# A change to a kernel

A Trainium2 kernel in raw Bass. Each change is traced through the code before it is run; then its result is given, and at the end why.

## The inputs

From the reference program:

~~~python
kernel_name = 'mk_prb_d2_jaxref_r8_61ae59'
~~~

The reference program's inputs, by name, type and shape:

~~~text
L0_attn_x: float32 [4, 512, 128]
L0_attn_down_w: float32 [128, 256]
L0_attn_down_b: float32 [256]
L0_attn_up_w: float32 [256, 128]
L0_attn_up_b: float32 [128]
L0_attn_wq: float32 [256, 256]
L0_attn_wk: float32 [256, 256]
L0_attn_wv: float32 [256, 256]
L0_attn_wo: float32 [256, 256]
L0_attn_W1: float32 [2, 128, 128]
L0_attn_b1: float32 [2, 1, 128]
L0_attn_ttt_ln_w: float32 [2, 128]
L0_attn_ttt_ln_b: float32 [2, 128]
L0_attn_lr_w: float32 [2, 1, 256]
L0_attn_lr_b: float32 [2]
L0_attn_tok_idx: float32 [16]
L0_attn_post_w: float32 [256]
L0_attn_post_b: float32 [256]
L0_attn_ln_w: float32 [256]
L0_attn_ln_b: float32 [256]
L0_ffn_cn_w1: float32 [128, 128]
L0_ffn_cn_b1: float32 [128]
L0_ffn_cn_w2: float32 [128, 64]
L0_ffn_cn_b2: float32 [64]
L0_ffn_cn_w3: float32 [64, 32]
L0_ffn_cn_b3: float32 [32]
L0_ffn_cn_w4: float32 [32, 1]
L0_ffn_cn_b4: float32 [1]
L0_ffn_gc_w1: float32 [128, 64]
L0_ffn_gc_b1: float32 [64]
L0_ffn_gc_w2: float32 [64, 32]
L0_ffn_gc_b2: float32 [32]
L0_ffn_gc_w3: float32 [32, 1]
L0_ffn_gc_b3: float32 [1]
L0_ffn_adaptive_range: float32 [1]
L1_attn_W_x: float32 [256, 128]
L1_attn_b_x: float32 [256]
L1_attn_W_g: float32 [256, 128]
L1_attn_b_g: float32 [256]
L1_attn_conv_w: float32 [256, 1, 3]
L1_attn_conv_b: float32 [256]
L1_attn_A_raw: float32 [256, 16]
L1_attn_B_ssm: float32 [256, 16]
L1_attn_C_ssm: float32 [256, 16]
L1_attn_W_dt: float32 [256, 128]
L1_attn_b_dt: float32 [256]
L1_attn_W_out: float32 [128, 256]
L1_attn_b_out: float32 [128]
L1_attn_ln_g: float32 [128]
L1_attn_ln_b: float32 [128]
L1_ffn_gate_w: float32 [128, 8]
L1_ffn_w1: float32 [8, 128, 64]
L1_ffn_b1: float32 [8, 64]
L1_ffn_w2: float32 [8, 64, 128]
L1_ffn_b2: float32 [8, 128]
~~~

## The kernel

This version passes the check below. Parts that the changes do not touch are left out, as marked.

~~~python
import math
from contextlib import ExitStack
import concourse.bass as bass
import numpy as np
from concourse import mybir
F32 = mybir.dt.float32
U32 = mybir.dt.uint32
ACT = mybir.ActivationFunctionType
ALU = mybir.AluOpType
AX = mybir.AxisListType.X
P = 128
B, L, D = 4, 512, 128
# ... lines 13 to 15 left out
H, F, K = 2, 128, 16
HD = H * F
STEPS = L // K
RING = 4
RC = 3 * F + 1
BW = 3 * K
NG = 32
# ... lines 23 to 27 left out
CONSTS = [("ident", P), ("twist", P), ("tri", P), ("blk", P), ("inv", P), ("head", 2), ("expo", 1),
# ... lines 29 to 36 left out
def constants():
# ... lines 38 to 44 left out
    put("ident", p == q)
    tw = np.zeros((P, P))
    for dst, src, sign in ((0, 2, 1), (1, 3, -1), (2, 0, -1), (3, 1, 1)):
        for i in range(32):
            tw[32 * src + i, 32 * dst + i] = sign
# ... lines 50 to 66 left out
class Chain:
    def __init__(self, eng, sem):
        self.eng, self.sem, self.n = eng, sem, 0
    def mark(self, ins):
        self.n += 1
        ins.then_inc(self.sem, 1)
    def link(self, ins):
        self.mark(ins)
        self.eng.wait_ge(self.sem, self.n)
def build(nc, a, const, out):
    ctx = ExitStack()
    with ctx, nc.allow_non_contiguous_dma(reason="bias columns and token regrouping"):
        at, ncol = constant_columns()
        taken = set()
        def unique(name):
            while name in taken:
                name += "_"
            taken.add(name)
            return name
        def sb(name, shape, dt=F32, c=ctx):
            return c.enter_context(nc.sbuf_tensor(unique(name), shape, dt))
        def sem(name, c=ctx):
            return c.enter_context(nc.semaphore(unique(name)))
        bank = [ctx.enter_context(nc.psum_tensor(f"bank{i}", [P, 512], F32)) for i in range(8)]
        cst = sb("cst", [P, ncol])
        def con(name, rows=P):
            lo, hi = at[name]
            return cst[0:rows, lo:hi]
# ... lines 95 to 105 left out
        m0 = ScanSetup(m1, sem)
# ... lines 107 to 120 left out
class ScanSetup:
    def __init__(self, m1, sem):
        rooms = [[m1.win[:].rearrange("p n q -> p (n q)"), 0], [m1.wst[:].rearrange("p n q -> p (n q)"), 0]]
        def lend(room, *shape, rows=P):
            n = math.prod(shape)
            view, lo = rooms[room]
            rooms[room][1] = lo + n
            assert lo + n <= NG * P
            v = view[0:rows, lo:lo + n]
            if len(shape) == 2:
                v = v.rearrange("p (x y) -> p x y", x=shape[0])
            elif len(shape) == 3:
                v = v.rearrange("p (x y z) -> p x y z", x=shape[0], y=shape[1])
            return v
        self.w_sb = lend(0, 2, B * H + 1, F)
        self.rows = lend(0, RING, RC)
        self.kqt = lend(1, RING, 2, B * BW)
# ... lines 138 to 144 stand in the diff
        self.rows_in = [sem(f"rows_in{p}") for p in range(RING)]
        self.stored = [sem(f"rows_stored{p}") for p in range(2)]
def layer0_in(nc, a, const, out, g):
    sb, sem, con, bank = g["sb"], g["sem"], g["con"], g["bank"]
    cst, xt, ffnT, rows_d = g["cst"], g["xt"], g["ffnT"], g["rows_d"]
    wo, wo_bias, up = g["wo"], g["wo_bias"], g["up"]
    with ExitStack() as c:
        xnT = sb("xnT", [P, TOK], c=c)
# ... lines 153 to 159 left out
        m0 = g["m0"]
# ... lines 161 to 184 left out
        def load(eng, group, dst, src):
            eng.dma_start(dst, src).then_inc(group, 16)
            loads[group] += 16
        col = lambda v, n: v.rearrange("(k p) -> p k", k=n)
        with ExitStack() as c1:
# ... lines 190 to 195 left out
            stored = m0.stored
# ... lines 197 to 205 left out
            mean = sb("mean", [P, B], c=c1)
# ... lines 207 to 218 left out
            narrow = lambda pair: bank[4 + pair]
# ... lines 220 to 222 left out
            def scan_constants(ch, dve):
                dve.wait_ge(bias_mm, 3)
                ch.mark(nc.vector.tensor_copy(m0.gr[:], bank[5][:, 0:F]))
                ch.mark(nc.vector.tensor_copy(m0.gbr[:], bank[5][:, F:2 * F]))
                nc.vector.tensor_copy(m0.b1r[:], bank[5][:, 2 * F:3 * F]).then_inc(biases_read, 1)
                ch.link(nc.vector.tensor_tensor(m0.ti[:], con("inv")[:, 0:K], m0.tok[:], ALU.add))
                ch.link(nc.vector.tensor_scalar(m0.ti[:], m0.ti[:], 0.0, None, ALU.max))
                ch.mark(nc.vector.tensor_tensor(m0.tim[:].rearrange("p (n k) -> p n k", k=K),
                                                con("tri").rearrange("p (n k) -> p n k", k=K),
                                                m0.ti[:, None, :].broadcast_to([P, P // K, K]), ALU.mult))
                ch.mark(nc.vector.tensor_scalar(m0.blkt[:], con("blk"), m0.ti[:, K - 1:K], None, ALU.mult))
                ch.mark(nc.vector.tensor_scalar(m0.headt[:], con("head"), m0.ti[:, K - 1:K], None, ALU.mult))
                ch.mark(nc.vector.tensor_reduce(m0.wmean[:], m0.w0[:], AX, ALU.add))
                dve.wait_ge(biases_read, 5)
                ch.mark(nc.vector.tensor_reduce(m0.bmean[:], m0.b1r[:], AX, ALU.add))
                ch.link(nc.vector.tensor_scalar(m0.grf[:], m0.gr[:], 0.5 / F, None, ALU.mult))
                ch.mark(nc.vector.tensor_scalar(m0.wmean[:], m0.wmean[:], 1.0 / F, None, ALU.mult))
                ch.mark(nc.vector.tensor_scalar(m0.bmean[:], m0.bmean[:], 1.0 / F, None, ALU.mult))
                ch.mark(nc.vector.tensor_tensor(m0.g2[:], m0.grf[:], m0.gr[:], ALU.mult))
                ch.link(nc.vector.tensor_tensor(m0.ggb[:], m0.grf[:], m0.gbr[:], ALU.mult))
                for h in range(H):
                    ch.mark(nc.vector.tensor_scalar(m0.w0c[:, h, :], m0.w0[:, h, :], m0.wmean[:, h:h + 1], None, ALU.subtract))
                ch.link(nc.vector.tensor_scalar(m0.bias0[:], m0.b1r[:], m0.bmean[:, 0:1], None, ALU.subtract))
                dve.sem_inc(biases_read, 1)
            with nc.Block() as block:
                @block.sync
                def _(sp):
# ... lines 250 to 263 left out
                    for dst, name in ((post_w, "post_w"), (post_b, "post_b"), (ln_w, "ln_w"), (ln_b, "ln_b")):
                        load(sp, late_in, dst[:], col(a["L0_attn_" + name], 2))
                    load(sp, late_in, upb_raw[:], a["L0_attn_up_b"].rearrange("(d o) -> d o", o=1))
                    for dst, name in ((cw1, "cn_w1"), (cw2, "cn_w2"), (gw1, "gc_w1"), (gw2, "gc_w2"), (gw3, "gc_w3")):
                        load(sp, late_in, dst[:], a["L0_ffn_" + name])
# ... lines 269 to 274 left out
                    for dst, name in ((cb1, "cn_b1"), (gb1, "gc_b1"), (gb2, "gc_b2")):
                        load(sp, late_in, dst[:], a["L0_ffn_" + name].rearrange("(p o) -> p o", o=1))
                    for dst, name in ((cb4, "cn_b4"), (gb3, "gc_b3"), (arange, "adaptive_range")):
                        load(sp, late_in, dst[:], a["L0_ffn_" + name].partition_broadcast(P))
                    for n, name in enumerate(("ttt_ln_w", "ttt_ln_b")):
                        sp.dma_start(m0.head_rows[:, n * F:(n + 1) * F], a["L0_attn_" + name]).then_inc(m0.ld, 16)
                    sp.dma_start(m0.head_rows[:, 2 * F:3 * F], a["L0_attn_b1"].rearrange("h o f -> h (o f)")).then_inc(m0.ld, 16)
                    sp.dma_start(m0.tok[:], a["L0_attn_tok_idx"].partition_broadcast(P)).then_inc(m0.ld, 16)
                    sp.dma_start(m0.w0[:], a["L0_attn_W1"].rearrange("h f g -> f h g")).then_inc(m0.ld, 16)
                    for i in range(NT):
# ... lines 285 to 291 left out
                        if i == NT - 2:
                            sp.wait_ge(stored[0], 32 * 7)
                            for t in range(RING):
                                sp.dma_start(m0.rows[:, t, :],
                                             rows_d[t].rearrange("b h j c -> (b h j) c")[:, 0:RC]).then_inc(m0.rows_in[t], 16)
                @block.vector
                def _(dve):
# ... lines 299 to 301 left out
                    for b in range(B):
                        dve.wait_ge(x_in[b], 16)
                        for i in range(b * TPB, (b + 1) * TPB):
                            ch.mark(nc.vector.bn_stats(stats[:, i, :], xt[:, i, :]))
                        dve.wait_ge(v_chain, ch.n)
                        for i in range(b * TPB, (b + 1) * TPB):
# ... lines 308 to 310 left out
                            else:
                                ch.mark(last)
                        dve.wait_ge(stats_done, b + 1)
                    def turned_copy(b):
                        dve.wait_ge(xnT_mm, b + 1)
                        ch.mark(nc.vector.tensor_copy(xnT[:, b * L:(b + 1) * L], bank[4 + b][:, :]))
                        turned_at.append(ch.n)
                    for b in range(B):
# ... lines 319 to 321 left out
                        for i in range(b * TPB, (b + 1) * TPB):
                            nc.vector.tensor_scalar(xn[:, i, :], xt[:, i, :], mv[:, i, 0:1], rstd[:, i:i + 1],
                                                    ALU.subtract, ALU.mult).then_inc(xn_done, 1)
# ... lines 325 to 329 left out
                    for n in range(8):
                        t, m = divmod(n, 2)
                        dve.wait_ge(sig_done, n + 1)
                        if n == 2:
                            dve.wait_ge(proj_in, loads[proj_in])
                            for h in range(H):
                                nc.vector.tensor_tensor(w4[:, :, h, F:2 * F], w4[:, :, h, 0:F],
                                                        wv[:, :, h * F:h * F + F], ALU.subtract).then_inc(w4_done, 1)
                            nc.vector.tensor_scalar(lrb[:], lrb[:], 0.5, None, ALU.mult).then_inc(biases_read, 1)
                        nc.vector.scalar_tensor_tensor(out=hT[:, m, t * 512:(t + 1) * 512], in0=bank[n % 4][:, :],
                                                       scalar=down_b[:, m:m + 1], in1=sig[:, n % 2, :],
                                                       op0=ALU.add, op1=ALU.mult).then_inc(hT_done, 1)
                    ch.link(nc.vector.tensor_reduce(mean[:], xnT[:, :].rearrange("p (b l) -> p b l", b=B), AX, ALU.add))
                    nc.vector.tensor_scalar(mean[:], mean[:], 1.0 / L, None, ALU.mult).then_inc(mean_done, 1)
# ... lines 344 to 348 left out
                    ch.mark(nc.vector.tensor_scalar(beta[:], arange[:], 0.3, None, ALU.mult))
                    dve.wait_ge(bias_mm, 2)
                    ch.mark(nc.vector.tensor_copy(wo_bias, bank[4][0:1, 0:HD]))
                    nc.vector.tensor_tensor(up_bias[:], bank[4][0:D, HD:HD + 1], upb_raw[:], ALU.add).then_inc(biases_read, 1)
                    for k in range(2):
                        ch.mark(nc.vector.tensor_scalar(wo[:, k, :], wo_raw[:, k, :], post_w[:, k:k + 1], None, ALU.mult))
                        ch.mark(nc.vector.tensor_scalar(up[:, k, :], up_raw[:, k, :], ln_w[:, k:k + 1], None, ALU.mult))
# ... lines 356 to 358 left out
                    nc.vector.tensor_scalar(alpha[:], alpha[:], arange[:, 0:1], 0.1, ALU.mult, ALU.add).then_inc(coefs_done, 1)
                    for cyc in range(CYC):
                        for b in range(B):
# ... lines 362 to 372 left out
                            if cyc + 1 < CYC:
                                ins = nc.vector.tensor_tensor(xs[cyc + 1][:, cols(b)], xs[cyc][:, cols(b)], move[:, b % 2, :], ALU.add)
                            else:
                                ins = nc.vector.scalar_tensor_tensor(out=ffnT[:, cols(b)], in0=xs[cyc][:, cols(b)],
# ... lines 377 to 380 left out
                def _(pe):
                    left = units()
# ... lines 383 to 396 left out
                    def head_constants():
                        pe.wait_ge(m0.ld, 80)
# ... lines 399 to 408 left out
                    def second(cyc, b):
                        j, pair = cyc * B + b, b // 2
                        pe.wait_ge(layer_act[0], j + 1)
                        if cyc and b % 2 == 0:
                            pe.wait_ge(layer_act[2], 2 * (cyc - 1) + pair + 1)
                        at = 64 * (b % 2)
                        nc.tensor.matmul(narrow(pair)[at:at + 64, :], cw2[:], h1[:, b, :], start=True, stop=True).then_inc(layer_mm[1], 1)
                    def third(cyc, pair):
                        pe.wait_ge(layer_act[1], 2 * cyc + pair + 1)
                        nc.tensor.matmul(narrow(pair)[64 * pair:64 * pair + 64, :], cw3d[:], h2[:, pair, :], start=True,
# ... lines 419 to 424 left out
                    for b in range(B):
                        pe.wait_ge(xn_done, TPB * (b + 1))
                        for i in range(TPB):
                            mm = nc.tensor.transpose(bank[4 + b][:, i * P:(i + 1) * P], xn[:, b * TPB + i, :], con("ident"))
# ... lines 429 to 456 left out
                    for b in range(B):
# ... lines 458 to 462 left out
                        nc.tensor.matmul(bank[6 + b % 2][:, :], con("twist"), xnT[:, cols(b)], start=True, stop=True).then_inc(twist_mm, 1)
                    pe.wait_ge(mean_done, 1)
                    pe.wait_ge(twisted, 3)
                    nc.tensor.matmul(bank[6][0:64, 0:B], gw1[:], mean[:], start=True, stop=True).then_inc(gc_mm, 1)
# ... lines 467 to 477 left out
                    for cyc in range(CYC):
                        for pair in range(2):
                            third(cyc, pair)
# ... lines 481 to 501 left out
                def _(act):
                    left = units()
# ... lines 504 to 511 left out
                    def fill():
                        rows_of(*next(left))
                    def gelu(dst, src, bias, mm, count, done):
                        act.wait_ge(mm, count)
                        act.activation(dst, src, ACT.Gelu, bias=bias).then_inc(done, 1)
                    def hidden1(cyc, b):
                        gelu(h1[:, b, :], wide(b)[:, :], cb1[:], layer_mm[0], cyc * B + b + 1, layer_act[0])
                    def hidden2(cyc, pair):
                        gelu(h2[:, pair, :], narrow(pair)[:, :], cb2d[:], layer_mm[1], cyc * B + 2 * pair + 2, layer_act[1])
                    def hidden3(cyc, pair):
                        own = slice(64 * pair, 64 * pair + 64)
                        gelu(h3[own, :], narrow(pair)[own, :], cb3d[own, :], layer_mm[2], 2 * cyc + pair + 1, layer_act[2])
# ... lines 524 to 539 left out
                    for b in range(B):
                        act.wait_ge(stats_done, b + 1)
                        s = slice(b * TPB, (b + 1) * TPB)
                        act.activation(std[:, s], mv[:, s, 1], ACT.Sqrt, bias=con("eps5")).then_inc(std_done, 1)
# ... lines 544 to 569 left out
                    for cyc in range(CYC):
                        for pair in range(2):
                            hidden3(cyc, pair)
# ... lines 573 to 578 left out
                        if cyc + 1 < CYC:
                            for pair, (b0, b1) in enumerate(pairs):
# ... lines 581 to 583 left out
                                hidden2(cyc + 1, pair)
# ... lines 585 to 589 left out
                def _(pool):
                    nc.gpsimd.memset(m0.kqt[:], 0.0)
                    pool.wait_ge(biases_read, 6)
                    nc.gpsimd.tensor_copy(m0.w_sb[:, 0, 0:H, :], m0.w0c[:])
                    nc.gpsimd.tensor_copy(m0.w_sb[:, 0, H, :], m0.bias0[:])
                    for b in range(1, B):
                        nc.gpsimd.tensor_copy(m0.w_sb[:, 0, b * H + 1:b * H + 1 + H, :], m0.w0c[:])
                    for cyc in range(CYC):
                        for b in range(B):
# ... lines 599 to 609 left out
                            nc.gpsimd.tensor_tensor(tws[cyc + 1][:, cols(b)], tws[cyc][:, cols(b)], turn[:, b % 2, :],
                                                    ALU.subtract).then_inc(turn_done, 1)
def wait(eng, s, v):
    if not (isinstance(v, int) and v <= 0):
        eng.wait_ge(s, v)
def run_steps(eng, step):
    for t in range(RING):
        step(t, t)
    with eng.Fori(1, STEPS // RING - 1) as lap:
        for p in range(RING):
            step(lap * RING + p, p)
    for p in range(RING):
        step(STEPS - RING + p, p, left=RING - 1 - p)
def ttt(nc, a, g):
    sb, sem, con, bank = g["sb"], g["sem"], g["con"], g["bank"]
    rows_d, attn_d = g["rows_d"], g["attn_d"]
    zbanks, zbar_bank, prep_bank = bank[4:6], bank[6], bank[7]
    R2 = 2 * F
    SLOTS = B * H + 1
    first_slot = lambda b: 0 if b == 0 else b * H + 1
    width = lambda b: 3 if b == 0 else H
    with ExitStack() as c:
# ... lines 632 to 640 stand in the diff
        st, mv, std = sb("zst", [P, 6], c=c), sb("zmv", [P, 2], c=c), sb("zstd", [P, 1], c=c)
        bst, bmv, bstd = sb("bst", [P, 6], c=c), sb("bmv", [P, 2], c=c), sb("bstd", [P, 1], c=c)
        r, rr, r2, brs = (sb(n, [P, 1], c=c) for n in ("zr", "zrr", "zr2", "brs"))
        es, sc = sb("es", [P, 1], c=c), sb("sc", [P, 1], c=c)
        gy, junk, gyr, xh = (sb(n, [P, F], c=c) for n in ("gy", "junk", "gyr", "xh"))
        grad, raw = sb("grad", [P, 2, F], c=c), sb("raw", [P, 2, F], c=c)
# ... lines 647 to 653 stand in the diff
        bst_done, brs_done, gyr_done = (sem(n, c) for n in ("bst_done", "brs_done", "gyr_done"))
        cc_done, xkm_done, xqb_done, ob_done = (sem(n, c) for n in ("cc_done", "xkm_done", "xqb_done", "ob_done"))
        gd_done, xg_done, rr_done = sem("gd_done", c), sem("xg_done", c), sem("rr_done", c)
        v_order, waited = sem("v_order", c), sem("waited", c)
        MARKS = 7
        with nc.Block() as block:
            @block.sync
            def _(sp):
# ... lines 662 to 665 left out
                at = lambda v, t: flat(v[t] if isinstance(t, int) else v[bass.ds(t, 1)])
                def load(s, p):
                    if isinstance(s, int) and s == RING:
                        for parity in range(2):
                            sp.wait_ge(m0.stored[parity], 32 * (NT // 2))
                    for used in (tr_mm, rr_done, xqb_done, xkm_done, gd_done):
                        wait(sp, used, s - RING + 1)
# ... lines 673 to 676 left out
                def step(t, p, left=RING):
                    if left >= RING:
                        load(t + RING, p)
                    if not (isinstance(t, int) and t == 0):
                        store(t - 1, (p - 1) % RING)
                    if 0 < left < TPB:
                        if left == TPB - 1:
                            for parity in range(2):
                                sp.wait_ge(ob_out[parity], 16 * (STEPS - P // K) // 2)
                        g["load_quarter"](sp, TPB - 1 - left)
                run_steps(sp, step)
                store(STEPS - 1, RING - 1)
                for p in range(2):
                    sp.wait_ge(ob_out[p], 16 * STEPS // 2)
            @block.tensor
            def _(pe):
                keys = lambda p: kqt[:, p, 0, :]
                queries = lambda p: kqt[:, p, 1, :]
                dense = lambda v: v.rearrange("f (b k j) -> f b k j", b=B, k=3)[:, :, 0:3:2, :]
# ... lines 696 to 702 stand in the diff
                def grams(s, p, pairs=True):
                    pe.wait_ge(kt_done, s + 1)
                    wait(pe, mask_done, s)
                    mm = nc.tensor.matmul(prep_bank[:, R2:R2 + P], kd[:, p % 2, :], dense(queries(p)), start=True, stop=True)
                    if pairs:
# ... lines 708 to 720 stand in the diff
                                mm = nc.tensor.matmul(dst[32 * b:32 * b + 32, 0:F], v[:, at:at + 2 * K],
                                                      w_sb[:, state, first_slot(b) + h, :], start=False, stop=(h == 1),
                                                      skip_group_check=True)
                    return mm
                def step(t, p, left=RING):
# ... lines 726 to 736 stand in the diff
                                mm = nc.tensor.matmul(bank[b][:, h * F:(h + 1) * F], xkm[own, p % 2, h, :], grad[own, p % 2, :],
# ... lines 738 to 753 stand in the diff
                        mm = nc.tensor.matmul(bank[b][:, h * F:(h + 1) * F], con("ident"), w0c[:, h, :],
                                              start=(h == 0), stop=False, skip_group_check=True)
                    if b == 0:
                        mm = nc.tensor.matmul(bank[0][:, 2 * F:3 * F], con("ident"), bias0[:], start=False, stop=False,
                                              skip_group_check=True)
                    mm.then_inc(upd_mm, 1)
                transposes(0, 0)
# ... lines 761 to 772 stand in the diff
            @block.scalar
            def _(act):
# ... lines 775 to 780 stand in the diff
                    nc.scalar.activation(kd[:, p % 2, :], prep_bank[:, 0:P], ACT.Copy).then_inc(kt_done, 1)
                def copy_state(t, b, state):
                    act.wait_ge(upd_mm, 4 * (t + 1) + b + 1)
                    at, n = first_slot(b), width(b)
                    nc.scalar.activation(w_sb[:, state, at:at + n, :], bank[b][:, 0:n * F].rearrange("f (h g) -> f h g", h=n),
                                         ACT.Copy).then_inc(w_done, 1)
                def z_deviation(s):
                    act.wait_ge(var_done, s + 1)
                    nc.scalar.activation(std[:], mv[:, 1:2], ACT.Sqrt, bias=con("eps6")).then_inc(std_done, 1)
                def zbar_deviation(t):
                    act.wait_ge(bvar_done, t + 1)
                    nc.scalar.activation(bstd[:], bmv[:, 1:2], ACT.Sqrt, bias=con("eps6")).then_inc(bstd_done, 1)
                def scaled(s):
                    act.wait_ge(rr_done, s + 1)
                    act.wait_ge(v_order, MARKS * s + GY)
                    nc.scalar.activation(gyr[:], gy[:], ACT.Copy, scale=rr[:, 0:1]).then_inc(gyr_done, 1)
                def zbar_raw(t, p):
                    act.wait_ge(zbar_mm, t + 1)
                    wait(act, xg_done, 2 * t - 3)
                    nc.scalar.activation(raw[:, p % 2, :], zbar_bank[:, 0:F], ACT.Copy).then_inc(raw_done, 1)
                def step(t, p, left=RING):
                    if not (isinstance(t, int) and t == 0):
                        zbar_deviation(t - 1)
                    if left:
# ... lines 805 to 811 left out
                    if left >= 3:
                        prep(t + 3, (p + 3) % RING)
                nc.scalar.activation(std[:], con("eps6"), ACT.Sqrt)
# ... lines 815 to 822 left out
            def _(pool):
                def prep(s, p):
                    pool.wait_ge(rows_in[p], 4 * s + (16 - 4 * p))
                    wait(pool, cc_done, s)
                    nc.gpsimd.tensor_tensor(gd[:], grf[:], rows[:, p, F:2 * F], ALU.mult).then_inc(gd_done, 1)
                    pool.wait_ge(gd_done, s + 1)
                    wait(pool, grad_done, s - 1)
                    nc.gpsimd.tensor_tensor(cc[:, p % 2, :], gd[:], ggb[:], ALU.add).then_inc(cc_done, 1)
                    wait(pool, ob_done, s - 3)
                    nc.gpsimd.tensor_tensor(xqb[:, p, :], rows[:, p, R2:3 * F], gbr[:], ALU.add).then_inc(xqb_done, 1)
                    wait(pool, upd_mm, 4 * s)
                    nc.gpsimd.tensor_tensor(xkm[:, p % 2, :, :], rows[:, p, 0:F][:, None, :].broadcast_to([P, H, F]),
                                            headt[:, :, None].broadcast_to([P, H, F]), ALU.mult).then_inc(xkm_done, 1)
                def output(t, p):
                    pool.wait_ge(brs_done, t + 1)
                    pool.sem_inc(waited, 1)
                    nc.gpsimd.tensor_scalar(xh[:], raw[:, p % 2, :], bmv[:, 0:1], brs[:, 0:1], ALU.subtract,
                                            ALU.mult).then_inc(xg_done, 1)
                    pool.wait_ge(xg_done, 2 * t + 1)
                    wait(pool, ob_done, t)
# ... lines 843 to 845 left out
                    wait(pool, ob_out[p % 2], 8 * t - 8 * (p % 2))
                    nc.gpsimd.tensor_tensor(ob[:, p % 2, :], xg[:], xqb[:, p, :], ALU.add).then_inc(ob_done, 1)
                def step(t, p, left=RING):
                    if left >= 2:
                        prep(t + 2, (p + 2) % RING)
                    if not (isinstance(t, int) and t == 0):
                        output(t - 1, (p - 1) % RING)
                prep(0, 0)
                prep(1, 1)
                run_steps(pool, step)
                output(STEPS - 1, RING - 1)
            @block.vector
# ... lines 858 to 873 stand in the diff
                    dve.wait_ge(bst_done, t + 1)
                    wait(dve, xg_done, 2 * t - 1)
                    plain()
                    nc.vector.bn_aggr(bmv[:], bst[:]).then_inc(bvar_done, 1)
                def zbar_scale(t):
                    dve.wait_ge(bstd_done, t + 1)
                    nc.vector.reciprocal(brs[:], bstd[:]).then_inc(brs_done, 1)
                def gradient(s, p, zbar, left):
                    n = [0]
                    def mark(ins):
                        n[0] += 1
                        ins.then_inc(v_order, 1)
                        return n[0]
                    def need(m):
                        dve.wait_ge(v_order, MARKS * s + m)
                    z, pz = zbanks[p % 2][:, 0:F], zbanks[p % 2][:, F:2 * F]
                    mean = mv[:, 0:1]
                    if zbar:
# ... lines 892 to 899 stand in the diff
                    dve.wait_ge(var_done, s + 1)
                    mark(nc.vector.scalar_tensor_tensor(out=pz, in0=z, scalar=mean, in1=g2[:],
                                                        op0=ALU.subtract, op1=ALU.mult))
                    if zbar:
                        zbar_scale(s - 2)
                    dve.wait_ge(std_done, s + 1)
                    need(mark(nc.vector.reciprocal(r[:], std[:])))
                    nc.vector.tensor_scalar(rr[:], rows[:, p, 3 * F:RC], 1.0, r[:, 0:1], ALU.add, ALU.mult).then_inc(rr_done, 1)
                    dve.wait_ge(cc_done, s + 1)
# ... lines 909 to 919 stand in the diff
                    assert n[0] == MARKS
                    dve.wait_ge(gyr_done, s + 1)
                    nc.vector.scalar_tensor_tensor(out=grad[:, p % 2, :], in0=z, scalar=sc[:, 0:1], in1=gyr[:],
                                                   op0=ALU.mult, op1=ALU.subtract).then_inc(grad_done, 1)
                def step(t, p, left=RING):
                    if left:
                        gradient(t + 1, (p + 1) % RING, not (isinstance(t, int) and t == 0), left - 1)
                    else:
# ... lines 928 to 935 stand in the diff
    sb, sem, con, bank = g["sb"], g["sem"], g["con"], g["bank"]
    xt, ffnT, attn_d, xn1, xn1T = g["xt"], g["ffnT"], g["attn_d"], g["xn1"], g["xn1T"]
    wo, wo_bias, up = g["wo"], g["wo_bias"], g["up"]
    with ExitStack() as c:
        yn, y2, tT = sb("yn", [P, 2, HD], c=c), sb("y2", [P, 2, HD], c=c), sb("tT", [P, 2, 2, HD], c=c)
        st, mv = sb("st", [P, 3, 6], c=c), sb("mv", [P, 2, 3, 2], c=c)
        std, rs, shift = sb("std", [P, 2, 3], c=c), sb("rs", [P, 2, 3], c=c), sb("oshift", [P, 2, 2], c=c)
        act_norms = sem("act_norms", c)
# ... lines 944 to 952 left out
        with nc.Block() as block:
# ... lines 954 to 958 left out
            def _(pool):
                m1.clear(nc)
                pool.wait_ge(m1.w_in, 16 * m1.loads)
                for n in range(7, TURNS):
                    i = tile(n - 7)
                    pool.wait_ge(cp_done, n)
                    nc.gpsimd.tensor_tensor(xn1[:, i, :], xn1[:, i, :], m1.out_b[:], ALU.add)
                    nc.gpsimd.tensor_tensor(xt[:, i, :], xt[:, i, :], m1.lnb[:], ALU.add)
            @block.vector
            def _(dve):
# ... lines 969 to 971 left out
                for n in range(TURNS):
# ... lines 973 to 979 left out
                    for part, ks in enumerate(((0, 1), (2,))):
                        ks = [k for k in ks if on(n, norms[k][0])]
                        if part and ks:
                            nc.vector.tensor_tensor(xt[:, ix, :], xt[:, ix, :], bank[5 - p][:, 0:D], ALU.add).then_inc(stats, 1)
# ... lines 984 to 1002 left out
                    if on(n, 6):
                        nc.vector.tensor_scalar(xn1[:, ix, :], xt[:, ix, :], mv[:, p, 2, 0:1], rs[:, p, 2:3],
                                                ALU.subtract, ALU.mult).then_inc(norm_done, 1)
            @block.scalar
            def _(act):
                for n in range(TURNS):
                    p = n % 2
                    def deviation(part, ks):
                        act.wait_ge(var_done, 2 * n + 1 + part)
                        nc.scalar.activation(std[:, p, ks], mv[:, p, ks, 1], ACT.Sqrt, bias=con("eps5")).then_inc(std_done, 1)
# ... lines 1013 to 1037 left out
            def _(pe):
                for n in range(1, TURNS):
# ... lines 1040 to 1046 left out
                    if on(n, 1):
                        for k in range(2):
                            ins = nc.tensor.transpose(bank[p][:, k * P:(k + 1) * P], yn[:, 1 - p, k * P:(k + 1) * P], con("ident"))
                    if on(n, 4):
                        for k in range(2):
                            ins = nc.tensor.transpose(bank[p][:, HD + k * P:HD + (k + 1) * P], y2[:, 1 - p, k * P:(k + 1) * P], con("ident"))
                    if n in (TURN_W, TURN_W + 1):
                        pe.wait_ge(m1.w_in, 16 * m1.loads)
                        for k in range(4):
                            w = 2 * (n - TURN_W) + k // 2
                            src = m1.raw[:, w, k % 2, :] if w < 3 else m1.raw_o[:, (k % 2) * P:(k % 2 + 1) * P]
                            nc.tensor.transpose(bank[2 + n - TURN_W][:, k * P:(k + 1) * P], src, con("ident"))
                    if on(n, 7):
                        ins = nc.tensor.transpose(bank[6 + p][:, 0:P], xn1[:, tile(n - 7), :], con("ident"))
# ... lines 1061 to 1064 left out
                    if on(n, 2):
                        dst = bank[2 + p][:, 0:HD]
                        nc.tensor.matmul(dst, con("ones", 1), wo_bias, start=True, stop=False)
                        for k in range(2):
                            ins = nc.tensor.matmul(dst, tT[:, 1 - p, 0, k * P:(k + 1) * P], wo[:, k, :], start=False, stop=(k == 1))
                    if on(n, 5):
                        i = tile(n - 5)
                        dst = bank[4 + p][:, 0:D]
                        nc.tensor.matmul(dst, ffnT[:, i * P:(i + 1) * P], con("ident"), start=True, stop=False)
                        for k in range(2):
                            ins = nc.tensor.matmul(dst, tT[:, 1 - p, 1, k * P:(k + 1) * P], up[:, k, :], start=False, stop=(k == 1))
                    if ins is not None:
# ... lines 1077 to 1079 left out
class Layer1:
# ... lines 1081 to 1098 left out
    def load(self, eng, a):
        def get(dst, src):
            eng.dma_start(dst, src).then_inc(self.w_in, 16)
# ... lines 1102 to 1111 left out
        for dst, name in ((self.bx, "b_x"), (self.bg, "b_g"), (self.bd, "b_dt"), (self.cb, "conv_b")):
            get(dst[:], A(name).rearrange("(k p) -> p k", k=2))
        get(self.cw[:], A("conv_w").rearrange("(k p) o w -> p k (o w)", k=2))
        for dst, name in ((self.out_b, "b_out"), (self.lng, "ln_g"), (self.lnb, "ln_b")):
            get(dst[:], A(name).partition_broadcast(P))
        for dst, name in ((self.a_raw, "A_raw"), (self.b_ssm, "B_ssm"), (self.c_ssm, "C_ssm")):
            get(dst[:], A(name).rearrange("(k p) s -> p k s", k=2))
# ... lines 1119 to 1125 left out
def layer1(nc, a, out, g):
    sb, sem, con, bank, m1 = g["sb"], g["sem"], g["con"], g["bank"], g["m1"]
# ... lines 1128 to 1132 left out
    with ExitStack() as c:
# ... lines 1134 to 1152 left out
        state = state_flat.rearrange("p (j b c) -> p j b c", j=NG, b=B)
# ... lines 1154 to 1185 left out
        half = lambda k: slice(k * P, (k + 1) * P)
# ... lines 1187 to 1193 left out
        def scale_add(nc, eng, m):
# ... lines 1195 to 1201 left out
            tt(zg[:, ts, :], zg[:, ts, :], xt[:, ts, :], ALU.add).then_inc(mine, 1)
        with nc.Block() as block:
            @block.tensor
            def _(pe):
# ... lines 1206 to 1213 left out
                def picks(t, qs):
# ... lines 1215 to 1219 left out
                    for q in qs:
                        two = slice(32 * q, 32 * q + 2)
                        nc.tensor.matmul(pick_bank(t, q)[:, :], con("pick")[two, :], gT[two, tok], start=True, stop=True).then_inc(pick_mm, 1)
                def down(t):
# ... lines 1224 to 1226 left out
                    for i in range(4):
                        dst = down_banks[t][:, i * P:(i + 1) * P]
# ... lines 1229 to 1239 left out
                def chunk_out(n):
# ... lines 1241 to 1245 left out
                    dst = bank[4 + n % 2]
# ... lines 1247 to 1252 left out
                def u_product(n):
# ... lines 1254 to 1256 left out
                    nc.tensor.matmul(bank[n % 2][:, :], wT[:, 0, half(k)], xn1T[:, row(b)], start=True, stop=True).then_inc(u_mm, 1)
                def gate_product(n):
# ... lines 1259 to 1261 left out
                    nc.tensor.matmul(bank[2 + n % 2][:, :], wT[:, 1, half(k)], xn1T[:, row(b)], start=True, stop=True).then_inc(g_mm, 1)
                def dt_product(n):
# ... lines 1264 to 1266 left out
                    nc.tensor.matmul(bank[4 + n % 2][:, :], wT[:, 2, half(k)], xn1T[:, row(b)], start=True, stop=True).then_inc(dt_mm, 1)
# ... lines 1268 to 1345 left out
            def _(act):
# ... lines 1347 to 1381 left out
                for n in range(NU):
# ... lines 1383 to 1387 left out
                    nc.scalar.activation(rl, bank[4 + n % 2][:, :], ACT.Relu, bias=m1.bd[:, k:k + 1],
                                         accum_out=dtr[:, k, b:b + 1]).then_inc(relu_done, 1)
# ... lines 1390 to 1402 left out
                for k in range(2):
                    nc.scalar.activation(ab[:, k:NU:2, :], ab[:, k:NU:2, :], ACT.Ln, bias=1.0, accum_out=dtl[:, k:k + 1]).then_inc(ln_done, 1)
# ... lines 1405 to 1413 left out
                for q in range(4):
                    for k in range(2):
                        nc.scalar.activation(win[quad(q), :, own(q, k)], lnar[quad(q), :, :], ACT.Exp,
                                             bias=con("shut")[quad(q), k:k + 1],
                                             scale=con("expo")[quad(q), :]).then_inc(win_done, 1)
# ... lines 1419 to 1429 left out
                for q in range(4):
                    nc.scalar.activation(wst[quad(q), :, own(q, 0)], ex2[quad(q), :, :], ACT.Identity,
                                         scale=con("head")[quad(q), 0:1]).then_inc(wst_done, 1)
# ... lines 1433 to 1438 left out
                for m in range(4):
                    ts = slice(4 * m, 4 * m + 4)
                    act.wait_ge(var_done, m + 1)
                    nc.scalar.activation(std[:, ts], mv[:, ts, 1], ACT.Sqrt, bias=con("eps5")).then_inc(std_done, 1)
# ... lines 1443 to 1446 left out
            def _(dve):
                ch = Chain(dve, moe_order)
                wide = lambda x: x[:, :, None].broadcast_to([P, NT, NE])
                def gates():
# ... lines 1451 to 1453 left out
                    nc.vector.tensor_tensor(lg, logits, wide(mx[:, :]), ALU.subtract).then_inc(mx_done, 1)
# ... lines 1455 to 1480 left out
                def add_experts(t):
# ... lines 1482 to 1484 left out
                    nc.vector.tensor_tensor(rows, rows, down_banks[t][:, :], ALU.add).then_inc(y_done, 1)
                def conv(n):
# ... lines 1487 to 1491 left out
                    nc.vector.tensor_scalar(cv[:, p, :], ub[:, p, 0:L], cw[:, k, 0:1], cb[:, k:k + 1], ALU.mult, ALU.add).then_inc(conv_done, 1)
                    dve.wait_ge(conv_done, 3 * n + 1)
                    nc.vector.scalar_tensor_tensor(out=cv[:, p, :], in0=ub[:, p, 1:L + 1], scalar=cw[:, k, 1:2], in1=cv[:, p, :],
                                                   op0=ALU.mult, op1=ALU.add).then_inc(conv_done, 1)
                    dve.wait_ge(conv_done, 3 * n + 2)
                    nc.vector.scalar_tensor_tensor(out=cv[:, p, :], in0=ub[:, p, 2:L + 2], scalar=cw[:, k, 2:3], in1=cv[:, p, :],
                                                   op0=ALU.mult, op1=ALU.add).then_inc(conv_done, 1)
                def blend(n):
                    b, k = divmod(n, 2)
                    dve.wait_ge(blend_in, n + 1)
                    nc.vector.tensor_tensor(uT[:, k, row(b)], cv[:, n % 2, :], df[:, n % 2, :], ALU.add).then_inc(uT_done, 1)
# ... lines 1503 to 1539 left out
                for k in range(2):
                    nc.vector.tensor_tensor(kex[:, k, :, :], lna[:, k, None, :].broadcast_to([P, TC, NS]),
                                            con("ramp0")[:, :, None].broadcast_to([P, TC, NS]), ALU.mult).then_inc(kex_stage, 1)
# ... lines 1543 to 1555 left out
                nc.vector.tensor_tensor(ex2, lnac[:, :, None].broadcast_to([P, NG, TC]),
                                        con("ramp1")[:, None, :].broadcast_to([P, NG, TC]), ALU.mult).then_inc(ex2_stage, 1)
# ... lines 1558 to 1564 left out
                nc.vector.tensor_reduce(kpad[:, 0:4:3, TC:2 * TC], kex, AX, ALU.add).then_inc(kex_stage, 1)
# ... lines 1566 to 1578 left out
                for m in range(8):
# ... lines 1580 to 1585 left out
                    nc.vector.memset(state[:, js, :, 0], 0.0).then_inc(scanned, 1)
                    if m < 4:
                        nc.vector.tensor_scalar(wst[quad(m), :, own(m, 1)], ex2[quad(m), :, :],
                                                con("head")[quad(m), 1:2], None, ALU.mult).then_inc(wst_done, 1)
# ... lines 1590 to 1620 left out
            def _(pool):
                nc.gpsimd.memset(gt, 0.0).then_inc(pool_stage, 3)
                for n in range(NU):
# ... lines 1624 to 1627 left out
                    nc.gpsimd.tensor_tensor(df[:, p, :], ub[:, p, 1:L + 1], cv[:, p, :], ALU.subtract).then_inc(diff_done, 1)
# ... lines 1629 to 1664 left out
~~~

## The check

Each version is built for the chip and then run in the instruction-level simulator with its race detector on. The run must end, and the outputs must be finite and agree with the reference within bounds. A version can fail by a data race, a semaphore race, a deadlock, NaN or inf, wrong values, a read of memory that it has not written, or a refusal by the build. The simulator fills memory that was never written with NaN and refuses most reads of bytes that still belong to an earlier tile.

## Change 1, to the kernel above

~~~diff
--- before.py
+++ after.py
@@ -138,7 +138,8 @@
         self.head_rows = lend(1, 3 * F, rows=H)
         self.w0, self.w0c = lend(1, H, F), lend(1, H, F)
         self.gr, self.grf, self.gbr, self.g2, self.ggb, self.b1r, self.bias0 = (lend(1, F) for _ in range(7))
-        self.tim, self.blkt = lend(1, P), lend(1, P)
+        self.tim_blkt = lend(1, 2 * P)
+        self.tim, self.blkt = self.tim_blkt[:, 0:P], self.tim_blkt[:, P:2 * P]
         self.tok, self.ti = lend(1, K), lend(1, K)
         self.headt, self.wmean, self.bmean = lend(1, H), lend(1, H), lend(1, 1)
         self.ld = sem("ttt_loads")
@@ -632,9 +633,9 @@
         m0 = g["m0"]
         rows, kqt, w_sb, w0c = m0.rows, m0.kqt, m0.w_sb, m0.w0c
         gr, grf, gbr, g2, ggb, bias0 = m0.gr, m0.grf, m0.gbr, m0.g2, m0.ggb, m0.bias0
-        tim, blkt, headt = m0.tim, m0.blkt, m0.headt
+        blkt, headt, tim_blkt = m0.blkt, m0.headt, m0.tim_blkt
         kd = sb("kd", [P, 2, P], c=c)
-        pm, pair = sb("pm", [P, 2, P], c=c), sb("pair", [P, 2, P], c=c)
+        masks = sb("masks", [P, RING, 2 * P], c=c)
         cc, xkm = sb("cc", [P, 2, F], c=c), sb("xkm", [P, 2, H, F], c=c)
         xqb, xg, ob = sb("xqb", [P, RING, F], c=c), sb("xg", [P, F], c=c), sb("ob", [P, 2, F], c=c)
         gd = sb("gd", [P, F], c=c)
@@ -647,7 +648,7 @@
         rows_in = m0.rows_in
         ob_out = [sem(f"ob_out{p}", c) for p in range(2)]
         tr_mm, kt_done, gram_mm = (sem(n, c) for n in ("tr_mm", "kt_done", "gram_mm"))
-        mask_done, pair_done = sem("mask_done", c), sem("pair_done", c)
+        mask_done = sem("mask_done", c)
         z_mm, var_done, std_done, grad_done = (sem(n, c) for n in ("z_mm", "var_done", "std_done", "grad_done"))
         upd_mm, zbar_mm, w_done = (sem(n, c) for n in ("upd_mm", "zbar_mm", "w_done"))
         bvar_done, bstd_done, raw_done = (sem(n, c) for n in ("bvar_done", "bstd_done", "raw_done"))
@@ -696,7 +697,6 @@
                 def transposes(s, p):
                     pe.wait_ge(rows_in[p], 4 * s + (16 - 4 * p))
                     wait(pe, mask_done, s - 1)
-                    wait(pe, pair_done, s - 1)
                     wait(pe, kt_done, s)
                     nc.tensor.transpose(prep_bank[:, 0:P], rows[:, p, 0:F], con("ident"))
                     nc.tensor.transpose(prep_bank[:, P:2 * P], rows[:, p, R2:3 * F], con("ident")).then_inc(tr_mm, 1)
@@ -708,13 +708,15 @@
                         mm = nc.tensor.matmul(prep_bank[:, R2 + P:R2 + 2 * P], kd[:, (p - 1) % 2, :], dense(keys(p)),
                                               start=True, stop=True)
                     mm.then_inc(gram_mm, 1)
+                def base_bias(dst, state, copied):
+                    if copied is not None:
+                        wait(pe, w_done, copied + 2)
+                    nc.tensor.matmul(dst[:, 0:F], con("ident"), w_sb[:, state, 2, :], start=True, stop=False,
+                                     skip_group_check=True)
                 def base(dst, v, state, copied):
                     for half in range(2):
                         if copied is not None:
                             wait(pe, w_done, copied + 2 * half + 2)
-                        if half == 0:
-                            nc.tensor.matmul(dst[:, 0:F], con("ident"), w_sb[:, state, 2, :], start=True, stop=False,
-                                             skip_group_check=True)
                         for h in range(H):
                             for b in (2 * half, 2 * half + 1):
                                 at = b * BW + h * K
@@ -726,11 +728,16 @@
                     g_t = grad[:, p % 2, :]
                     pe.wait_ge(grad_done, t + 1)
                     if left:
-                        pe.wait_ge(pair_done, t + 1)
-                        nc.tensor.matmul(zbanks[(p + 1) % 2][:, 0:F], pair[:, p % 2, :], g_t, start=False, stop=True,
-                                         skip_group_check=True).then_inc(z_mm, 1)
+                        pe.wait_ge(mask_done, t + 2)
+                        nc.tensor.matmul(zbanks[(p + 1) % 2][:, 0:F], masks[:, (p + 1) % RING, P:2 * P], g_t, start=False,
+                                         stop=True, skip_group_check=True).then_inc(z_mm, 1)
+                        nc.tensor.matmul(bank[0][:, 2 * F:3 * F], blkt, g_t, start=False, stop=False, skip_group_check=True)
+                    wait(pe, raw_done, t)
+                    base_bias(zbar_bank, p % 2, None if isinstance(t, int) and t == 0 else 4 * (t - 1))
+                    if left >= 3:
+                        transposes(t + 3, (p + 3) % RING)
+                    if left:
                         pe.wait_ge(xkm_done, t + 1)
-                        nc.tensor.matmul(bank[0][:, 2 * F:3 * F], blkt[:], g_t, start=False, stop=False, skip_group_check=True)
                         for h in range(H):
                             for b in range(B):
                                 own = slice(32 * b, 32 * b + 32)
@@ -738,16 +745,14 @@
                                                       start=False, stop=False, skip_group_check=True)
                                 if h == H - 1:
                                     mm.then_inc(upd_mm, 1)
+                    base(zbar_bank, queries(p), p % 2, None if isinstance(t, int) and t == 0 else 4 * (t - 1))
                     if left >= 2:
                         grams(t + 2, (p + 2) % RING)
-                    wait(pe, raw_done, t)
-                    base(zbar_bank, queries(p), p % 2, None if isinstance(t, int) and t == 0 else 4 * (t - 1))
                     pe.wait_ge(mask_done, t + 1)
-                    nc.tensor.matmul(zbar_bank[:, 0:F], pm[:, p % 2, :], g_t, start=False, stop=True,
+                    nc.tensor.matmul(zbar_bank[:, 0:F], masks[:, p % RING, 0:P], g_t, start=False, stop=True,
                                      skip_group_check=True).then_inc(zbar_mm, 1)
-                    if left >= 3:
-                        transposes(t + 3, (p + 3) % RING)
                     if left >= 2:
+                        base_bias(zbanks[p % 2], (p + 1) % 2, 4 * t)
                         base(zbanks[p % 2], keys((p + 2) % RING), (p + 1) % 2, 4 * t)
                 def state_bank(b):
                     for h in range(H):
@@ -761,12 +766,14 @@
                 state_bank(0)
                 state_bank(1)
                 transposes(1, 1)
+                base_bias(zbanks[0], 0, None)
                 base(zbanks[0], keys(0), 0, None).then_inc(z_mm, 1)
                 pe.wait_ge(kt_done, 2)
                 grams(0, 0, pairs=False)
                 state_bank(2)
                 state_bank(3)
                 grams(1, 1)
+                base_bias(zbanks[1], 0, None)
                 base(zbanks[1], keys(1), 0, None)
                 transposes(2, 2)
                 run_steps(pe, step)
@@ -775,6 +782,7 @@
                 GY = 4
                 def prep(s, p):
                     act.wait_ge(tr_mm, s + 1)
+                    wait(act, mask_done, s)
                     nc.scalar.activation(kqt[:, p, :, :].rearrange("f n (b k j) -> f (n b) k j", b=B, k=3)[:, :, 0:3:2, :],
                                          prep_bank[:, 0:2 * P].rearrange("f (m h j) -> f m h j", m=2 * B, h=H),
                                          ACT.Copy)
@@ -858,16 +866,16 @@
             def _(dve):
                 def plain():
                     dve.sem_inc(waited, 1)
-                def query_mask(s, p, read):
-                    dve.wait_ge(gram_mm, s + 1)
-                    dve.wait_ge(kt_done, s + read)
-                    wait(dve, zbar_mm, s - 1)
-                    nc.vector.scalar_tensor_tensor(out=pm[:, p % 2, :], in0=prep_bank[:, R2:R2 + P], scalar=1.0,
-                                                   in1=tim[:], op0=ALU.add, op1=ALU.mult).then_inc(mask_done, 1)
-                def pair_mask(s, p):
+                def first_mask():
+                    dve.wait_ge(gram_mm, 1)
+                    dve.wait_ge(kt_done, 2)
+                    nc.vector.scalar_tensor_tensor(out=masks[:, 0, 0:P], in0=prep_bank[:, R2:R2 + P], scalar=1.0,
+                                                   in1=tim_blkt[:, 0:P], op0=ALU.add, op1=ALU.mult).then_inc(mask_done, 1)
+                def next_masks(s, p):
                     dve.wait_ge(gram_mm, s + 2)
-                    nc.vector.scalar_tensor_tensor(out=pair[:, p % 2, :], in0=prep_bank[:, R2 + P:R2 + 2 * P],
-                                                   scalar=1.0, in1=blkt[:], op0=ALU.add, op1=ALU.mult).then_inc(pair_done, 1)
+                    wait(dve, zbar_mm, s - 2)
+                    nc.vector.scalar_tensor_tensor(out=masks[:, (p + 1) % RING, :], in0=prep_bank[:, R2:R2 + 2 * P], scalar=1.0,
+                                                   in1=tim_blkt[:], op0=ALU.add, op1=ALU.mult).then_inc(mask_done, 1)
                 def zbar_variance(t, p):
                     dve.wait_ge(raw_done, t + 1)
                     nc.vector.bn_stats(bst[:], raw[:, p % 2, :]).then_inc(bst_done, 1)
@@ -892,8 +900,6 @@
                         zbar_variance(s - 2, p)
                     dve.wait_ge(z_mm, s + 1)
                     stats = mark(nc.vector.bn_stats(st[:], z))
-                    if not (isinstance(s, int) and s == 0):
-                        query_mask(s, p, 2 if left else 1)
                     need(stats)
                     plain()
                     nc.vector.bn_aggr(mv[:], st[:]).then_inc(var_done, 1)
@@ -909,11 +915,12 @@
                     gys = mark(nc.vector.scalar_tensor_tensor(out=gy[:], in0=pz, scalar=r[:, 0:1], in1=cc[:, p % 2, :],
                                                               op0=ALU.mult, op1=ALU.add))
                     mark(nc.vector.tensor_scalar(r2[:], r[:], r[:, 0:1], 1.0 / F, ALU.mult, ALU.mult))
+                    need(gys)
+                    sums = mark(nc.vector.scalar_tensor_tensor(out=junk[:], in0=z, scalar=mean, in1=gy[:],
+                                                               op0=ALU.subtract, op1=ALU.mult, accum_out=es[:]))
                     if left and not (isinstance(s, int) and s == 0):
-                        pair_mask(s, p)
-                    need(gys)
-                    need(mark(nc.vector.scalar_tensor_tensor(out=junk[:], in0=z, scalar=mean, in1=gy[:],
-                                                             op0=ALU.subtract, op1=ALU.mult, accum_out=es[:])))
+                        next_masks(s, p)
+                    need(sums)
                     dve.wait_ge(rr_done, s + 1)
                     need(mark(nc.vector.scalar_tensor_tensor(out=sc[:], in0=es[:], scalar=r2[:, 0:1], in1=rr[:],
                                                              op0=ALU.mult, op1=ALU.mult)))
@@ -928,8 +935,8 @@
                         for late in (t - 1, t):
                             zbar_variance(late, (p + late - t) % RING)
                             zbar_scale(late)
-                query_mask(0, 0, 2)
-                pair_mask(0, 0)
+                first_mask()
+                next_masks(0, 0)
                 gradient(0, 0, False, RING)
                 run_steps(dve, step)
 def layer0_out(nc, a, g):
~~~

### Trace

1. Hunks in order.
- ScanSetup: `tim` and `blkt` become the halves of one `lend(1, 2 * P)`, same total.
- `pm`, `pair` replaced by `masks` [P, RING, 2P]; `pair_done` removed.
- `transposes`: the `pair_done` wait is dropped.
- The `start=True` bias matmul moves from `base` into `base_bias`.
- PE `step` reordered: z matmul, `blkt` matmul (now ahead of the `xkm_done` wait), `base_bias(zbar_bank)`, `transposes(t+3)`, updates, `base`, `grams(t+2)`, zbar matmul, `base_bias` and `base` on `zbanks`.
- PE prologue: two `base_bias` calls.
- ACT `prep`: new `wait(act, mask_done, s)`.
- DVE: `first_mask` and `next_masks` replace `query_mask` and `pair_mask`; the `kt_done` wait survives only in `first_mask`; the call moves behind `sums`.

2. Counts. `first_mask` makes `mask_done` 1. `next_masks(s)` makes it s+2, waits `gram_mm >= s+2` (that is `grams(s+1)`) and writes slot (s+1)%4. `gradient(s)` calls it for s=1..30, since `left-1` is 0 at s=31. The final value is 32. PE waits t+2 at t≤30 and t+1 at t≤31, so both maxima of 32 are reached. `grams` runs for 0..31. Marks stay at 7: stats, pz, r, gys (GY=4), r2, sums, sc.

3. Values and first writes. Slot (s+1)%4, columns 0:P, holds the query gram of s+1 times `tim`, read by the zbar matmul of step s+1 after `mask_done >= s+2`. Columns P:2P hold the pair gram times `blkt`, read at step s after the same count. This is the old arithmetic. Slot 0 columns P:2P are first read at t=3, written by `next_masks(3)`. `scan_constants` writes both halves of `tim_blkt` through `m0.tim` and `m0.blkt`. The DVE instruction has one PSUM input of 256 columns inside bank 7, which is legal. Growth is 4096 − 2048 = 2 KiB per partition.

4. Slot reuse. `next_masks(s)` overwrites the slot read by the zbar matmul of step s−3 and the z matmul of step s−4. `wait(dve, zbar_mm, s - 2)` is met by exactly step s−3, and matmuls complete in program order per the Trainium skill's "TensorE: Matmul & The Clock Gate". That wait closes the reuse.

5. Bank 7, which has three users: PE writes, ACT reads columns 0:256, DVE reads 256:512. The Trainium skill's "PSUM — Partial Sum Buffer" states that two engines on one bank and quadrant collide even on disjoint columns and even read against read, so each pair needs an order.
- `transposes(t+3)` waits `mask_done >= t+2` (`next_masks(t)` finished) and `kt_done >= t+3` (ACT `prep(t+2)` finished).
- `next_masks(t+1)` needs `gram_mm >= t+3`, from `grams(t+2)`, which now follows `transposes(t+3)` on PE. Ordered.
- ACT `prep(t+3)` waits `tr_mm >= t+4` and `mask_done >= t+3`, so it follows `next_masks(t+1)` and therefore `grams(t+2)`. With t=0: `prep(3)` waits for 3, given by `next_masks(1)` after `grams(2)`.
- `grams(t+3)` in the next step waits `kt_done >= t+4` and `mask_done >= t+3`.
- `next_masks(t+1)` against `prep(t+2)`: `grams(t+2)` waited `kt_done >= t+3`, which replaces the dropped `kt_done` wait.
The steady state is serialised: transposes, grams, masks, prep.

6. Prologue on bank 7. `grams(0)` follows `kt_done >= 2`. `prep(1)` now waits `mask_done >= 1`. That increment comes from `first_mask`, which waits `gram_mm >= 1` and `kt_done >= 2`. Which instruction gives `kt_done` its second increment? The only printed increment is the last line of ACT `prep`: `activation(kd[:, p % 2, :], ...).then_inc(kt_done, 1)`. One increment per call agrees with `pe.wait_ge(kt_done, s + 1)` in `grams(s)`, which reads the `kd` slot of s. So the value 2 requires `prep(1)`.

7. Is `prep(1)` really called with s=1? ACT's prologue lines (815 to 822) are left out. The printed lines fix the matter anyway: `step` supplies `prep(t + 3)` from t=0 only, while PE waits for `kt_done >= 2` before `grams(0, 0)` and before `run_steps`. The passing version must therefore run `prep` for s=0 and s=1 ahead of the loop, and `act.wait_ge(tr_mm, s + 1)` has to be 2 to read the output of `transposes(1, 1)`.

8. Semaphores by hand.
- `transposes(0, 0)`: `tr_mm`=1. `prep(0)`: `wait(act, mask_done, 0)` is skipped because v ≤ 0; `kt_done`=1.
- `transposes(1, 1)`: `mask_done` wait of 0 skipped, `kt_done >= 1` met; `tr_mm`=2.
- PE issues `base_bias` and `base`, `z_mm`=1, then stops at `pe.wait_ge(kt_done, 2)`.
- ACT `prep(1)`: `tr_mm >= 2` is met; `wait(act, mask_done, 1)` has v=1, so it is a real wait, and `mask_done` is 0.
- DVE's first call is `first_mask()`, stopped at `dve.wait_ge(gram_mm, 1)`; `gram_mm` is raised only by `grams`, behind PE's wait.
ACT waits on DVE, DVE waits on PE and on ACT, PE waits on ACT. No other engine increments `mask_done`, `kt_done` or `gram_mm`. The cycle never opens, on any schedule. The statement of step 5 holds for s≥3 only; at s=1 the new wait asks for a mask that depends on the waiter's own output.

9. s=2 for comparison: `prep(2)` waits `mask_done >= 2`, from `next_masks(0, 0)` after `grams(1)`, which needs only `kt_done >= 2`. This one would be met once s=1 had passed, so s=1 is the sole blocked call of the prologue.

10. Accesses before the stop. PE writes banks 0, 1, 4 and 7; ACT reads bank 7 once. `transposes(1, 1)` waits for that read through `kt_done >= 1`. `base_bias(zbanks[0], 0, None)` followed by `base` is the old instruction sequence, reading `w_sb[:, 0, 2, :]`, which Pool filled in the earlier block as slot `H`=2. Nothing new is raced ahead of the stop.

11. Remaining places, never reached. The `blkt` matmul writes `bank[0]` before the `xkm_done` wait; ACT's `copy_state(t-1, 0)` reads that bank. `grad_done >= t+1` precedes it, and the previous step's `base_bias(zbanks...)` waited `w_done >= 4(t-1)+2`, which covers that copy. `base_bias(zbar_bank)` keeps `wait(pe, raw_done, t)` ahead of it. Between its `start=True` and the later accumulations lie only writes to banks 7 and 0 to 3, so the written-bits of bank 6 stay intact. `base_bias(zbanks[p % 2])` overwrites the z of step t, released by `grad_done >= t+1`.

12. Weighing. The build should accept every operand, and the extra 2 KiB cannot be summed from the printed lines but is small. The steady-state ordering and the values are sound. The cycle of step 8, between `wait(act, mask_done, s)` at s=1, `first_mask` and `pe.wait_ge(kt_done, 2)`, is certain and comes before the first scan step. The run is expected to stop there in a deadlock.

Verdict before the run: it deadlocks (chance of passing: 3 in 100).

### Result

The version deadlocked.

~~~text
DeadlockException: Deadlock detected!
simulate(): machine quiescent with 9 timeline(s) still parked — deadlock:
  Core 0: PE waits for ACT, ACT waits for DVE, DVE waits for PE.
  The program has branches, so an instruction said to be still to come may never run.
  Core 0: PE is stuck at I-1287 (EventSemaphore, just before kernel.py:706): kt_done (Sem160) is 1 and must be >= 2. ACT I-1910 (Activation, kernel.py:789) would add 1, but comes 1 instruction after I-1909, where ACT is stuck; 10 more instructions would add to it.
  Core 0: ACT is stuck at I-1909 (Activation, kernel.py:786): mask_done (Sem162) is 0 and must be >= 1. DVE I-2562 (TensorScalarPtr, kernel.py:872) would add 1, but comes 1 instruction after I-2561, where DVE is stuck; 11 more instructions would add to it.
  Core 0: DVE is stuck at I-2561 (EventSemaphore, just before kernel.py:872): gram_mm (Sem161) is 0 and must be >= 1. PE I-1288 (Matmult, kernel.py:706) would add 1, but comes 1 instruction after I-1287, where PE is stuck; 11 more instructions would add to it.
  Core 0: PL is stuck at I-2267 (TensorTensor, kernel.py:842): upd_mm (Sem167) is 2 and must be >= 4. PE I-1290 (Matmult, kernel.py:759) would add 1, but comes 3 instructions after I-1287, where PE is stuck; 45 more instructions would add to it.
  Core 0: SP is stuck at I-1109 (EventSemaphore, just befor
~~~

## Trying a fix

Step 8's cycle: `kt_done` 1 of 2 (PE), `mask_done` 0 of 1 (ACT), `gram_mm` 0 of 1 (DVE); message cut at SP. `prep(1)` must skip its wait: `first_mask` already follows it. Prologue `transposes(2, 2)` also lost `pair_done`; it must precede `grams(1, 1)`, as in the loop.

~~~diff
--- before.py
+++ after.py
@@ -773,8 +773,8 @@
                 state_bank(2)
                 state_bank(3)
+                transposes(2, 2)
                 grams(1, 1)
                 base_bias(zbanks[1], 0, None)
                 base(zbanks[1], keys(1), 0, None)
-                transposes(2, 2)
                 run_steps(pe, step)
             @block.scalar
@@ -783,5 +783,6 @@
                 def prep(s, p):
                     act.wait_ge(tr_mm, s + 1)
-                    wait(act, mask_done, s)
+                    if not (isinstance(s, int) and s == 1):
+                        wait(act, mask_done, s)
                     nc.scalar.activation(kqt[:, p, :, :].rearrange("f n (b k j) -> f (n b) k j", b=B, k=3)[:, :, 0:3:2, :],
                                          prep_bank[:, 0:2 * P].rearrange("f (m h j) -> f m h j", m=2 * B, h=H),
~~~

`prep(1)` can now raise `kt_done` to 2, which frees `grams(0, 0)` and then `first_mask`. `transposes(2, 2)` needs `mask_done` 1 and `kt_done` 2, both available; `next_masks(0, 0)` follows `grams(1, 1)`, and `prep(2)` still waits for `mask_done` 2, protecting `kd` slot 0. No count or space changes. The remaining risk is ACT's left-out order in the loop, where `prep(t + 3)` waits on `next_masks(t + 1)`; it likely comes after everything that mask needs. Chance of passing: 87 in 100.

The patched version passed the check.

The run confirms that the cycle is gone and that the new prologue order builds and runs to the end; it was not run on a chip. The swap, untested alone, is not proven needed. "it must precede `grams(1, 1)`" is too strong: a PE wait for the second mask would also order it. The forecast guessed at ACT's left-out loop order. The second hunk removes the cycle. The first orders `transposes(2, 2)` before `next_masks(0, 0)`, two accesses to bank 7 that must not overlap.

## Why change 1 failed

The deciding rule comes from the code: `wait` skips only integer counts of 0 or less, so a wait for a count of s is real from s=1. Before the change ACT's `prep` had no wait of its own on DVE, and `transposes(1, 1)` skipped its waits for masks, so this cycle could not form.

For the prologue's transposes, the Trainium skill's "PSUM — Partial Sum Buffer" gives the rule: two engines on one bank and quadrant collide even at disjoint columns. The dropped `pair_done` wait had kept them apart.

A chip would hang at the cycle too (not run), since none of the three waits can ever be met.

The trace in hindsight. Step 8 decided it. Step 7 inferred the call `prep(1)` from left-out lines; the message confirms it.

Step 9 is false in "needs only `kt_done >= 2`": `grams(1, 1)` also waits `mask_done >= 1`. Step 10 is false in "ACT reads bank 7 once": `prep(0)` issues two activations on it.

Step 5 is false in saying that the `kt_done >= t+3` wait of `grams(t+2)` replaces the dropped `kt_done` wait. That wait stood before the change. The dropped one put the mask of gram s behind `prep(s+1)`, and that pair is now ordered the other way round, by ACT's new `mask_done` wait. Step 3 omits the 1.0 that is added to each gram before the product with `tim` or `blkt`.

Step 11's `w_done` count rested on ACT's left-out `copy_state` calls.

The trace missed the prologue's `transposes(2, 2)`. In the failing version it waits, besides `rows_in`, only for `mask_done >= 1` and `kt_done >= 2`, so its write to bank 7 is unordered against the read in `next_masks(0, 0)`: likely a second fault behind the deadlock, not run alone. In the patched version the transposes come before `grams(1, 1)`, whose `gram_mm` increment that mask awaits, so the pair is ordered.

To carry over. When a wait indexed by the step number is added to a helper that the prologue also calls, evaluate it at each s for which the prologue calls the helper, and follow the awaited increment back to see whether it depends on anything that the waiting engine does only after the wait.
